# A change to a kernel

A Trainium2 kernel in raw Bass. Each change is traced through the code before it is run; then its result is given, and at the end why.

## The inputs

From the reference program:

~~~python
kernel_name = 'mk_dlrm_tower_d1_rec_r8_baf3f6'
~~~

The reference program's inputs, by name, type and shape:

~~~text
dense_ctx: float32 [512, 16]
ids: int32 [512, 39]
tbl_0: float32 [125000, 16]
tbl_1: float32 [1250, 16]
tbl_2: float32 [125000, 16]
tbl_3: float32 [125000, 16]
tbl_4: float32 [1000, 16]
tbl_5: float32 [1000, 16]
tbl_6: float32 [1000, 16]
tbl_7: float32 [12500, 16]
tbl_8: float32 [125000, 16]
tbl_9: float32 [125000, 16]
tbl_10: float32 [125000, 16]
tbl_11: float32 [1000, 16]
tbl_12: float32 [1250, 16]
tbl_13: float32 [12500, 16]
tbl_14: float32 [125000, 16]
tbl_15: float32 [125000, 16]
tbl_16: float32 [1000, 16]
tbl_17: float32 [1250, 16]
tbl_18: float32 [12500, 16]
tbl_19: float32 [1250, 16]
tbl_20: float32 [1250, 16]
tbl_21: float32 [1250, 16]
tbl_22: float32 [12500, 16]
tbl_23: float32 [125000, 16]
tbl_24: float32 [12500, 16]
tbl_25: float32 [12500, 16]
tbl_26: float32 [1000, 16]
tbl_27: float32 [1250, 16]
tbl_28: float32 [1000, 16]
tbl_29: float32 [12500, 16]
tbl_30: float32 [1000, 16]
tbl_31: float32 [1000, 16]
tbl_32: float32 [125000, 16]
tbl_33: float32 [125000, 16]
tbl_34: float32 [1000, 16]
tbl_35: float32 [1250, 16]
tbl_36: float32 [125000, 16]
tbl_37: float32 [12500, 16]
tbl_38: float32 [12500, 16]
W_top1: float32 [272, 512]
b_top1: float32 [512]
W_top2: float32 [512, 256]
b_top2: float32 [256]
W_top3: float32 [256, 1]
L0_rec_W0: float32 [128, 1521]
L0_rec_W1: float32 [128, 4992]
~~~

## The kernel

This version passes the check below. Parts that the changes do not touch are left out, as marked.

~~~python
from contextlib import ExitStack
import numpy as np
import concourse.bass as bass
from concourse import mybir
F32 = mybir.dt.float32
F32R = mybir.dt.float32r
I32 = mybir.dt.int32
ALU = mybir.AluOpType
ACT = mybir.ActivationFunctionType
P = 128
B, F, D, H = 512, 39, 16, 128
M1, M2, DENSE = 512, 256, 16
TILES = B // P
CB = 512 // D
COLS = P // CB
NG, GB = 4, 8
GF = F + 1
CHUNKS = 6
LEFT = F * (F + 1) // 2 - CHUNKS * P
# ... lines 20 to 27 stand in the diff
def base_fields():
    extra = list(range(LEFT, LEFT + P - 3 * F))
# ... lines 30 to 55 left out
    uses = [("emb", 0), ("base", 0)] if first else [("tr", -1), ("emb", 0), ("base", 0), ("xT", -2)]
# ... lines 57 to 59 left out
T_FIRST, T_LATER, T_END = t_uses(True), t_uses(False), [("tr", -1), ("xT", -2), ("xT", -1)]
BEGIN = -5
# ... lines 62 to 78 stand in the diff
            return ctx.enter_context(nc.sbuf_tensor(name, shape, dt))
        def ps(name, shape):
            return ctx.enter_context(nc.psum_tensor(name, shape, F32))
# ... lines 82 to 89 stand in the diff
        ident_sb = sb("ident_sb", [P, P])
        base_sb = sb("base_sb", [P, 2, 512])
        prod = sb("prod", [P, STEPS, 2, 512])
        prod_hi = sb("prod_hi", [P, STEPS, 2, 512], F32R)
        prod_lo = sb("prod_lo", [P, LAST, 2, 512], F32R)
        w0_hi = sb("w0_hi", [P, CHUNKS + 1, H], F32R)
        w0_lo = sb("w0_lo", [P, CHUNKS, H], F32R)
        w1_sb = sb("w1_sb", [P, F, H])
        x1_sb = sb("x1_sb", [P, 2, 512])
        x1T_hi = sb("x1T_hi", [P, COLS, NG, H], F32R)
        x1T_lo = sb("x1T_lo", [P, COLS, NG, H], F32R)
        e_rows = sb("e_rows", [P, 2, NG, SPLIT])
        e_diag = [sb(f"e_diag{i}", [P, NG, 2, GB, GF], F32R) for i in range(COLS)]
        ones_sb = sb("ones_sb", [P, GB])
        gram_sb = sb("gram_sb", [P, GF, P])
        z1T = sb("z1T", [P, B])
        z2T = sb("z2T", [P, B])
# ... lines 107 to 110 left out
        z_lo = sb("z_lo", [P, 2, E], F32R)
        wt2_sb = sb("wt2_sb", [P, M1 // P, M2])
# ... lines 113 to 119 stand in the diff
        dense3_sb, wt1d3_sb = prod[0:LROWS, LAST, 0, :], prod[0:LROWS, LAST, 1, :]
        wt1_hi, wt1_lo = prod_hi[:, 0, :, :], prod_lo[:, 0, :, :]
# ... lines 122 to 131 left out
        h2_late = x1_sb[:, 1, 0:2 * P].rearrange("p (k n) -> p k n", n=P)
# ... lines 133 to 139 stand in the diff
        h1_ps = [sel_ps[m // 2][:, m % 2, 0:E] for m in range(M1 // P)]
        h2_ps = [x1_ps[:, 0:E], sel_ps[0][:, 0, 0:E]]
        y_ps = sel_ps[0][0:1, 1, :]
        h1_late_ps, h2_late_ps = sel_ps[1][:, 0, :], sel_ps[1][:, 1, 0:M2]
        ids_in = sem("ids_in")
# ... lines 145 to 153 stand in the diff
        w0_ready = sem("w0_ready")
        diag_zero = sem("diag_zero")
        diag_ready = sem("diag_ready")
        emb_hi_done = sem("emb_hi_done")
        emb_lo_done = sem("emb_lo_done")
# ... lines 159 to 172 left out
        z_done = sem("z_done")
        z_taken = sem("z_taken")
# ... lines 175 to 190 left out
        y_done = sem("y_done")
        y_out = sem("y_out")
        block = ctx.enter_context(nc.Block())
        @block.sync
# ... lines 195 to 204 stand in the diff
            sp.dma_start(w1_sb[:, :, :], w1).then_inc(w1_in, 16)
            sp.dma_start(wt1_sb[:, :, :], wt1[0:2 * P, :].rearrange("(k p) n -> p k n", p=P)).then_inc(tower_in, 16)
            sp.dma_start(wt2_sb[:, :, :], wt2.rearrange("(k p) n -> p k n", p=P)).then_inc(tower_in, 16)
            sp.dma_start(wt3_sb[:, :], wt3).then_inc(tower_in, 16)
            sp.dma_start(b1_sb[:, :], b1).then_inc(tower_in, 16)
# ... lines 210 to 251 stand in the diff
                return sel_r[:, c * P:(c + 1) * P]
            def samples(b0, n):
                return embT[:, b0:b0 + n, :].rearrange("p b d -> p (b d)")
# ... lines 255 to 266 stand in the diff
                if q == 3:
                    pe.wait_ge(embT_done, count(tile, 3, 1))
                for k in range(4):
                    mm = nc.tensor.transpose(emb_ps(q)[0:SPLIT, k * P:(k + 1) * P],
                                             emb_split[:, :, 4 * q + k], ident_sb[:, :])
# ... lines 272 to 278 stand in the diff
                t_turn(tile, ("tr", c))
                for g in range(NG):
                    b0 = (c % COLS) * CB + g * GB
# ... lines 282 to 286 left out
            def transpose_x1(tile, c):
                t_turn(tile, ("xT", c))
                pe.wait_ge(x1_taken, count(tile, COLS, c + 1))
                for g in range(NG):
                    mm = nc.tensor.transpose(t_ps[:, g * P:(g + 1) * P], x1_sb[:, c % 2, g * P:(g + 1) * P],
                                             ident_sb[:, :])
# ... lines 293 to 304 stand in the diff
                        mm = nc.tensor.matmul(sel_ps[s % 2][:, a, :], selector(1 + 2 * s + a), column(c),
                                              start=True, stop=True)
                else:
                    mm = nc.tensor.matmul(sel_ps[s % 2][0:LROWS, 0, :], selector(1 + CHUNKS)[:, 0:LROWS],
                                          column(c), start=True, stop=True)
# ... lines 310 to 318 stand in the diff
                    for a in range(2):
                        k = 2 * s + a
                        hi, lo = prod_hi[:, s, a, :], prod_lo[:, s, a, :]
# ... lines 322 to 327 left out
                mm.then_inc(main_done, 1)
            def gram(tile, c, g):
                if g == 0:
# ... lines 331 to 340 stand in the diff
                nc.tensor.matmul(o, x1T_hi[:, c % COLS, g, :], e_hi, start=True, stop=False)
                nc.tensor.matmul(o, x1T_hi[:, c % COLS, g, :], e_lo, start=False, stop=False)
                nc.tensor.matmul(o, x1T_lo[:, c % COLS, g, :], e_hi, start=False, stop=True).then_inc(g_done, 1)
            def layer2(tile, j0, j1):
                if j0 == 0:
                    pe.wait_ge(g_taken, count(tile, SLOTS, 0))
                for j in range(j0, j1):
                    mm = nc.tensor.matmul(z_ps[:, 0:P], w1_sb[:, j, :], gram_sb[:, j, :],
                                          start=(j == 0), stop=(j == F - 1))
                if j1 == F:
                    mm.then_inc(z_done, 1)
# ... lines 352 to 365 left out
            def tower2(m):
# ... lines 367 to 370 left out
                for k in range(M1 // P):
# ... lines 372 to 374 left out
                    mm = nc.tensor.matmul(h2_ps[m], wt2_lo[:, k, cols], h1_hi[:, k, :], start=False,
# ... lines 376 to 382 stand in the diff
                    base_rows(tile, 0)
                    for n in range(3):
                        partners(tile, n)
                for n in steps(tile):
                    c, s = divmod(n, STEPS)
                    if (n + 3 < 0 or not last) and n != -3:
                        partners(tile, n + 3)
                    if n < 0 or not last:
                        main(tile, n)
                    if n == -3 and not last:
                        partners(tile, 0)
                    if n == -4:
                        emb_rows(tile, -1)
                        if not last:
                            for q in range(4):
                                transpose_emb(tile, q)
                    if n == -3 and not last:
                        base_rows(tile, 0)
                    if s == 0 and n >= 0 and not last:
                        base_rows(tile, c + 1)
                    if n in (SLOTS + BEGIN - 1, BEGIN):
                        for g in range(2):
                            gram(tile, *((0, g) if n > 0 else (-4, g + 2)))
                    if n in (-3, -2):
                        for g in range(2):
                            gram(tile, -3, 2 * (n + 3) + g)
                    if 0 <= n < 4 and not first:
                        for i in range(2 * n, 2 * n + 2):
                            gram(tile, i // NG - 2, i % NG)
                    if last and 1 <= n <= M1 // P:
                        tower1(n - 1)
                    if Z_BEGIN <= n < Z_BEGIN + Z_STEPS and not first and not last:
                        j = n - Z_BEGIN
                        layer2(tile, j * F // Z_STEPS, (j + 1) * F // Z_STEPS)
                    if n == -2:
                        transpose_x1(tile, -2)
                    if s == 0 and n >= 0 and not (first and c == 0) and not (last and c > 0):
# ... lines 420 to 437 stand in the diff
                nc.tensor.matmul(o, wt1d3_r[:, cols], dense3_r[:, E:B], start=True, stop=False)
                nc.tensor.matmul(o, wt1_sb[:, 0, cols], z1T[:, E:B], start=False, stop=False)
                mm = nc.tensor.matmul(o, wt1_sb[:, 1, cols], z2T[:, E:B], start=False, stop=True)
            mm.then_inc(h1_late_ps_done, 1)
# ... lines 442 to 455 left out
            mm.then_inc(y_ps_done, 1)
        @block.scalar
        def _(act):
            def copy(o, i):
# ... lines 460 to 469 stand in the diff
                    act.wait_ge(t_full, t_count(tile, ("emb", 0)))
                else:
                    act.wait_ge(emb_turned, count(tile, 3, min(q + 1, 3)))
                done = copy(embT[:, :, 4 * q:4 * q + 4].rearrange("p b d -> p d b"),
                            emb_ps(q)[0:SPLIT, :].rearrange("p (d b) -> p d b", d=4))
# ... lines 475 to 486 stand in the diff
                act.wait_ge(t_full, t_count(tile, ("xT", c)))
                copy(x1T_hi[:, c % COLS, :, :].rearrange("p n h -> p (n h)"), t_ps[:, :]).then_inc(xT_hi_done, 1)
# ... lines 489 to 495 stand in the diff
                else:
                    copy(prod_hi[0:LROWS, s, 0, :], prod[0:LROWS, s, 0, :]).then_inc(hi_done, 1)
            def take_x1(tile, c):
                act.wait_ge(main_done, count(tile, SLOTS, STEPS * (c + 1)))
# ... lines 500 to 514 stand in the diff
                if i == 0:
                    act.wait_ge(tower_in, 5 * 16)
                act.wait_ge(main_done, TILES * SLOTS - 3 + i)
                copy([wt1_hi, wt2_hi][i], [wt1_sb, wt2_sb][i][:, :, :]).then_inc(wt_hi_done, 1)
            def take_h1(m):
                if m == 0:
                    act.wait_ge(main_done, TILES * SLOTS)
                    act.wait_ge(lo_done, TILES * SLOTS)
                act.wait_ge(h1_ps_done, m + 1)
# ... lines 524 to 530 stand in the diff
                        take_embT(tile, q)
                    take_base(tile, 0)
                    products_hi(tile, 0)
                for n in steps(tile):
# ... lines 535 to 570 left out
                    if last and n == 0:
# ... lines 572 to 587 stand in the diff
                relu(h2[:, m, :], h2_ps[m], b2_sb[:, m:m + 1]).then_inc(h2_done, 1)
# ... lines 589 to 591 left out
            act.wait_ge(h2_late_ps_done, 1)
# ... lines 593 to 615 stand in the diff
                    nc.vector.tensor_tensor(prod[:, s, :, :], sel_ps[s % 2][:, :, :], base,
                                            ALU.mult).then_inc(mult_done, 1)
                else:
                    nc.vector.tensor_tensor(prod[0:LROWS, s, 0, :], sel_ps[s % 2][0:LROWS, 0, :],
                                            base_sb[0:LROWS, c % 2, :], ALU.mult).then_inc(mult_done, 1)
# ... lines 621 to 627 stand in the diff
                             prod_hi[:, s, :, :].bitcast(F32)).then_inc(lo_done, 1)
                else:
                    subtract(prod_hi[32:64, s, 0, :], prod[32:64, s, 0, :],
                             prod_hi[32:64, s, 0, :].bitcast(F32)).then_inc(lo_done, 1)
            def take_x1T(tile, c):
                dve.wait_ge(xT_hi_done, count(tile, COLS, c + 1))
                subtract(x1T_lo[:, c % COLS, :, :].rearrange("p n h -> p (n h)"), t_ps[:, :],
# ... lines 635 to 643 stand in the diff
                subtract(z_lo[:, 1, :], z2T[:, 0:E], z_hi[:, 1, :].bitcast(F32)).then_inc(z_ready, 1)
# ... lines 645 to 648 left out
            def h1_low(m):
# ... lines 650 to 656 stand in the diff
                    multiply(tile, 1)
                    products_lo(tile, 0)
                for n in steps(tile):
                    c, s = divmod(n, STEPS)
                    if n + 2 < 0 or not last:
                        multiply(tile, n + 2)
                    if n + 1 < 0 or not last:
                        products_lo(tile, n + 1)
                    if n == BEGIN and not last:
                        split_emb(tile)
                    if n == -1:
                        take_x1T(tile, -2)
                    if s == 1 and n > 0 and not (first and c == 0) and not (last and c > 0):
                        take_x1T(tile, c - 1)
                    if n == Z_BEGIN + Z_STEPS and not first:
                        take_z(tile)
                    if last and n == 0:
                        weights_low(0)
# ... lines 675 to 707 stand in the diff
    partner, left = pair_tables()
    base = base_fields()
    sel = np.zeros((SPLIT, CHUNKS + 2, P), np.float32)
    rows = np.arange(P)
    left_rows = [(r + v, v, w) for r in (0, 32, 64) for v, w in left.items()]
    for s in range(2):
        sel[s * F + np.array(base), 0, rows] = 1
        for c in range(CHUNKS):
# ... lines 716 to 722 stand in the diff
                       + [(p, CHUNKS, i, j) for p, i, j in left_rows]):
        w0a[p, c] = w0[:, i * F + j]
        if i != j:
            w0b[p, c] = w0[:, j * F + i]
    dense, wt1 = np.asarray(inputs["dense_ctx"]), np.asarray(inputs["W_top1"])
    dense3, wt1d3 = np.zeros((LROWS, B), dense.dtype), np.zeros((LROWS, M1), wt1.dtype)
# ... lines 729 to 737 stand in the diff
        "ones_col": (np.arange(P)[:, None] // D == np.arange(GB)[None, :]).astype(np.float32),
# ... lines 739 to 745 left out
        "b1": np.asarray(inputs["b_top1"]).reshape(M1 // P, P).T,
# ... lines 747 to 753 stand in the diff
           for n, a in arrays.items()}
    out = nc.dram_tensor("y_dram", (1, B), F32, kind="ExternalOutput").ap()
    tables = [aps.pop(f"tbl_{f}") for f in range(F)]
    build(nc, tables=tables, out=out, **aps)
    r = run_bass_kernel_spmd(nc, [{f"{n}_dram": a for n, a in arrays.items()}], core_ids=[0])
    return r.results[0]["y_dram"].reshape(B, 1)
~~~

## The check

Each version is built for the chip and then run in the instruction-level simulator with its race detector on. The run must end, and the outputs must be finite and agree with the reference within bounds. A version can fail by a data race, a semaphore race, a deadlock, NaN or inf, wrong values, a read of memory that it has not written, or a refusal by the build. The simulator fills memory that was never written with NaN and refuses most reads of bytes that still belong to an earlier tile. The race detector takes semaphore waits and drains, with what follows from them, as order. Queue order serves between TensorE's matmuls and transposes, except in the row-tile case below; on another engine it does not order a compute instruction's write after an earlier compute instruction's read, whatever the distance. It also counts as data races, when nothing orders them, two engines on one PSUM bank and 32-partition quadrant, reads included; two matmuls from different row tiles of one tiling mode into one bank and quadrant; and two Pool instructions in which different Q7 cores both read or both write the same 16 partitions, the cores being counted from each operand's start partition. A wait on an engine's compute instruction covers its earlier compute instructions. Most reads of SBUF or PSUM bytes last written under another tensor's name are refused, padding included.

## Change 1, to the kernel above

~~~diff
--- before.py
+++ after.py
@@ -20,8 +20,23 @@
 STEPS = 4
 SLOTS = COLS * STEPS
 SPLIT = 2 * F
-PARTS = 3
-PF = F // PARTS
+ROWS_A, ROWS_B = 1000, 1250
+SPAN_A, SPAN_B = 8, 16
+KEYS_A, KEYS_B = ROWS_A // SPAN_A, -(-ROWS_B // SPAN_B)
+SIZES = [125000, 1250, 125000, 125000, 1000, 1000, 1000, 12500, 125000, 125000, 125000, 1000, 1250, 12500,
+         125000, 125000, 1000, 1250, 12500, 1250, 1250, 1250, 12500, 125000, 12500, 12500, 1000, 1250, 1000,
+         12500, 1000, 1000, 125000, 125000, 1000, 1250, 125000, 12500, 12500]
+FIELDS_A = [f for f in range(F) if SIZES[f] == ROWS_A]
+FIELDS_B = [f for f in range(F) if SIZES[f] == ROWS_B]
+ORDER = FIELDS_A + FIELDS_B + [f for f in range(F) if SIZES[f] > ROWS_B]
+NA, NB = len(FIELDS_A), len(FIELDS_B)
+SMALL = NA + NB
+LATE = 4
+B_ROW = 32
+KEY_ROWS = B_ROW + NB
+WA, WB = SPAN_A * D, SPAN_B * D
+PART_ENDS = [SMALL, SMALL + 11, F]
+PARTS = len(PART_ENDS)
 LAST = STEPS - 1
 E = B - P
 LROWS = 96
@@ -62,17 +77,23 @@
 END = 6
 Z_BEGIN, Z_STEPS = 4, 5
 def steps(tile):
-    return range(BEGIN if tile is not None else 0, END if isinstance(tile, int) else SLOTS + BEGIN)
+    return range(BEGIN if tile > 0 else 0, END if tile == TILES else SLOTS + BEGIN)
 def count(tile, per_tile, k):
-    return k if tile is None else tile * per_tile + (per_tile + k)
+    return tile * per_tile + k
 def t_count(tile, use):
-    if tile is None:
+    if tile == 0:
         return T_FIRST.index(use) + 1
+    before = (tile - 1) * len(T_LATER) + len(T_FIRST)
     if use == ("tr", -2):
-        return tile * len(T_LATER) + len(T_FIRST)
-    uses = T_END if isinstance(tile, int) else T_LATER
-    return tile * len(T_LATER) + (len(T_FIRST) + uses.index(use) + 1)
-def build(nc, ids, dense3, sel, ident, ones_col, w0a, w0b, w1, wt1, wt1d3, wt2, wt3, b1, b2, tables, out):
+        return before
+    uses = T_END if tile == TILES else T_LATER
+    return before + uses.index(use) + 1
+def part(p):
+    return (PART_ENDS[p - 1] if p else 0), PART_ENDS[p]
+def looked_up_fields(tile, p):
+    first, end = part(p)
+    return range(max(first, SMALL if tile == 0 else LATE), end)
+def build(nc, ids, keys, small, marks, dense3, sel, ident, ones_col, w0a, w0b, w1, wt1, wt1d3, wt2, wt3, b1, b2, tables, out):
     ctx = ExitStack()
     with ctx:
         def sb(name, shape, dt=F32):
@@ -82,8 +103,7 @@
         def sem(name):
             return ctx.enter_context(nc.semaphore(name))
         ids_sb = sb("ids_sb", [P, TILES * F], I32)
-        idx = sb("idx", [P, F], I32)
-        emb = sb("emb", [P, F * D])
+        emb = sb("emb", [P, TILES, F * D])
         emb_split = sb("emb_split", [P, SPLIT, D])
         embT = sb("embT", [SPLIT, P, D], F32R)
         sel_r = sb("sel_r", [SPLIT, (CHUNKS + 2) * P], F32R)
@@ -113,7 +133,28 @@
         wt3_sb = sb("wt3_sb", [P, M2 // P])
         b1_sb = sb("b1_sb", [P, M1 // P])
         b2_sb = sb("b2_sb", [P, M2 // P])
-        y_sb = sb("y_sb", [1, B])
+        y_sb = e_rows[0:1, :, :, :].rearrange("p c n f -> p (c n f)")[:, 0:B]
+        marks_sb = sb("marks_sb", [P, 2 + SPAN_B])
+        keys_sb = x1_sb[0:KEY_ROWS, 0, :].bitcast(I32)
+        keys_r = embT[0:KEY_ROWS, 0:B // D, :].rearrange("p b d -> p (b d)")
+        rows_r = embT[0:KEY_ROWS, B // D:B // D + 3, :].rearrange("p b d -> p (b d)")
+        place_a = sb("place_a", [P, TILES, NA], I32)
+        place_b = sb("place_b", [P, NB], I32)
+        gram_flat = gram_sb[:, :, :].rearrange("p j b -> p (j b)")
+        prod_hi_flat = prod_hi[:, :, :, :].rearrange("p s a n -> p (s a n)")
+        prod_lo_flat = prod_lo[:, :, :, :].rearrange("p s a n -> p (s a n)")
+        small_sb = gram_flat[0:KEYS_A, 0:NA * WA + NB * WB]
+        picked = gram_flat[:, NA * WA + NB * WB:NA * WA + NB * WB + 1024]
+        masks = gram_flat[:, NA * WA + NB * WB + 1024:]
+        mask_a = masks[:, 0:NA * SPAN_A].rearrange("p (f a) -> p f a", a=SPAN_A)
+        mask_b = masks[:, 128:128 + NB * SPAN_B].rearrange("p (f a) -> p f a", a=SPAN_B)
+        mask_l = masks[:, 256:256 + (TILES - 1) * LATE * SPAN_A].rearrange("p (t f a) -> p t f a", f=LATE, a=SPAN_A)
+        small_hi = prod_hi_flat[0:KEYS_A, 0:NA * WA + NB * WB]
+        small_lo_a = prod_lo_flat[0:KEYS_A, 0:NA * WA]
+        small_lo_b = x1T_hi[0:KEYS_A, :, :, :].rearrange("p c n h -> p (c n h)")
+        hot = x1T_lo[0:KEYS_A, :, :, :].rearrange("p c n h -> p (c n) h")
+        hot_b = prod_lo_flat[0:KEYS_B, NA * WA:NA * WA + (SMALL - 16) * P].rearrange("k (f b) -> k f b", b=P)
+        hot_l = prod_lo_flat[0:KEYS_A, 1536:1536 + LATE * (B - P)].rearrange("k (f b) -> k f b", b=B - P)
         w0a_sb = prod[:, 0, :, :].rearrange("p a n -> p (a n)")[:, 0:(CHUNKS + 1) * H]
         w0b_sb = prod[:, 1, :, :].rearrange("p a n -> p (a n)")[:, 0:(CHUNKS + 1) * H]
         sel_sb = prod[0:SPLIT, 2, :, :].rearrange("p a n -> p (a n)")
@@ -133,7 +174,8 @@
         sel_ps = [ps(f"sel_ps{i}", [P, 2, 512]) for i in range(2)]
         x1_ps = ps("x1_ps", [P, 512])
         t_ps = ps("t_ps", [P, 512])
-        gz_ps = [ps(f"gz_ps{i}", [P, 512]) for i in range(2)]
+        gz_pair = ps("gz_ps", [P, 2, 512])
+        gz_ps = [gz_pair[:, i, :] for i in range(2)]
         z_ps = gz_ps[1]
         def emb_ps(q):
             return [gz_ps[0], gz_ps[1], t_ps, gz_ps[0]][q]
@@ -145,9 +187,18 @@
         consts_in = sem("consts_in")
         w1_in = sem("w1_in")
         tower_in = sem("tower_in")
-        idx_ready = sem("idx_ready")
-        look_up_begun = sem("look_up_begun")
-        looked_up = [sem(f"looked_up{p}") for p in range(PARTS)]
+        keys_in = sem("keys_in")
+        small_in = sem("small_in")
+        looked_up = [[sem(f"looked_up{t}_{p}") for p in range(PARTS)] for t in range(TILES)]
+        rows_ready = sem("rows_ready")
+        keys_ready = sem("keys_ready")
+        spread_done = sem("spread_done")
+        hot_done = sem("hot_done")
+        small_hi_done = sem("small_hi_done")
+        small_ready = sem("small_ready")
+        found_done = sem("found_done")
+        picked_done = sem("picked_done")
+        small_done = sem("small_done")
         sel_ready = sem("sel_ready")
         w0_sum = sem("w0_sum")
         w0_hi_done = sem("w0_hi_done")
@@ -195,10 +246,12 @@
         def _(sp):
             sp.dma_start(ids_sb[:, :].rearrange("p (t f) -> p t f", f=F),
                          ids.rearrange("(t p) f -> p t f", p=P)).then_inc(ids_in, 16)
+            sp.dma_start(keys_sb, keys).then_inc(keys_in, 16)
+            sp.dma_start(marks_sb[:, :], marks).then_inc(keys_in, 16)
+            sp.dma_start(ident_sb[:, :], ident).then_inc(keys_in, 16)
             sp.dma_start(sel_sb, sel).then_inc(consts_in, 16)
             sp.dma_start(w0a_sb, w0a).then_inc(consts_in, 16)
             sp.dma_start(w0b_sb, w0b).then_inc(consts_in, 16)
-            sp.dma_start(ident_sb[:, :], ident).then_inc(consts_in, 16)
             sp.dma_start(ones_sb[:, :], ones_col).then_inc(consts_in, 16)
             sp.dma_start(dense3_sb, dense3).then_inc(consts_in, 16)
             sp.dma_start(wt1d3_sb, wt1d3).then_inc(consts_in, 16)
@@ -210,42 +263,30 @@
             sp.dma_start(b2_sb[:, :], b2).then_inc(tower_in, 16)
             sp.wait_ge(diag_ready, COLS)
             def diagonals(tile):
-                for c in range(0 if tile is None else -1, 0 if isinstance(tile, int) else COLS - 1):
+                for c in range(-1 if tile > 0 else 0, 0 if tile == TILES else COLS - 1):
                     sp.wait_ge(t_free, t_count(tile, ("tr", c)))
                     for g in range(GB):
                         rows = slice(g * D, (g + 1) * D)
                         sp.dma_start(e_diag[c % COLS][rows, :, :, g, 0:F].bitcast(F32),
                                      e_rows[rows, c % 2, :, :].rearrange("p n (s f) -> p n s f", s=2),
                                      ).then_inc(diag_in[c % COLS], 16)
-            diagonals(None)
-            with sp.Fori(0, TILES - 1) as u:
-                diagonals(u)
-            diagonals(TILES - 1)
+            for t in range(TILES + 1):
+                diagonals(t)
             sp.wait_ge(y_done, 1)
-            sp.dma_start(out, y_sb[:, :]).then_inc(y_out, 16)
+            sp.dma_start(out, y_sb).then_inc(y_out, 16)
             sp.wait_ge(y_out, 16)
         @block.gpsimd
         def _(pool):
             pool.wait_ge(ids_in, 16)
             def look_up(tile):
                 for p in range(PARTS):
-                    if tile is None:
-                        rows_of = ids_sb
-                    else:
-                        rows_of = idx
-                        pool.wait_ge(emb_lo_done, tile * PARTS + (p + 1))
-                        nc.gpsimd.tensor_copy(idx[:, p * PF:(p + 1) * PF],
-                                              ids_sb[:, bass.ds((tile + 1) * F + p * PF, PF)]).then_inc(idx_ready, 1)
-                        pool.wait_ge(idx_ready, tile * PARTS + (p + 1))
-                        pool.sem_inc(look_up_begun, 1)
-                    for f in range(p * PF, (p + 1) * PF):
+                    for f in looked_up_fields(tile, p):
                         pool.indirect_dma_start(
-                            emb[:, f * D:(f + 1) * D], None, tables[f],
-                            bass.IndirectOffsetOnAxis(ap=rows_of[:, f:f + 1], axis=0),
-                        ).then_inc(looked_up[p], 16)
-            look_up(None)
-            with pool.Fori(0, TILES - 1) as u:
-                look_up(u)
+                            emb[:, tile, f * D:(f + 1) * D], None, tables[f],
+                            bass.IndirectOffsetOnAxis(ap=ids_sb[:, tile * F + f:tile * F + f + 1], axis=0),
+                        ).then_inc(looked_up[tile][p], 16)
+            for t in range(TILES):
+                look_up(t)
         @block.tensor
         def _(pe):
             def selector(c):
@@ -255,12 +296,12 @@
             def column(c):
                 return samples(c % COLS * CB, CB)
             def t_turn(tile, use):
-                if tile is not None or use != T_FIRST[0]:
+                if tile > 0 or use != T_FIRST[0]:
                     pe.wait_ge(t_free, t_count(tile, use) - 1)
             def transpose_emb(tile, q):
                 if q == 0:
                     pe.wait_ge(emb_lo_done, count(tile, PARTS, PARTS))
-                if q < 2 and tile is not None:
+                if q < 2 and tile > 0:
                     pe.wait_ge(g_taken, count(tile, SLOTS, -3 * NG - 1 + q))
                 if q == 2:
                     t_turn(tile, ("emb", 0))
@@ -272,7 +313,7 @@
                 mm.then_inc(t_full if q == 2 else emb_turned, 1)
             def base_rows(tile, c):
                 t_turn(tile, ("base", c))
-                if tile is None and c == 0:
+                if tile == 0 and c == 0:
                     pe.wait_ge(embT_done, 3)
                 nc.tensor.matmul(t_ps[:, :], selector(0), column(c), start=True, stop=True).then_inc(t_full, 1)
             def emb_rows(tile, c):
@@ -293,12 +334,12 @@
                 mm.then_inc(t_full, 1)
             def partners(tile, n):
                 c, s = divmod(n, STEPS)
-                if tile is not None or n >= 2:
+                if tile > 0 or n >= 2:
                     pe.wait_ge(mult_done, count(tile, SLOTS, n - 1))
                 if n == 0:
                     pe.wait_ge(t_free, t_count(tile, ("emb", 0)))
                     pe.wait_ge(embT_done, count(tile, 3, 3))
-                    if tile is None:
+                    if tile == 0:
                         pe.wait_ge(sel_ready, 1)
                 if s < LAST:
                     for a in range(2):
@@ -310,9 +351,9 @@
                 mm.then_inc(sel_done, 1)
             def main(tile, n):
                 c, s = divmod(n, STEPS)
-                if tile is None and n == 0:
+                if tile == 0 and n == 0:
                     pe.wait_ge(w0_ready, 1)
-                if s == 0 and (tile is not None or c > 0):
+                if s == 0 and (tile > 0 or c > 0):
                     pe.wait_ge(x1_taken, count(tile, COLS, c))
                 pe.wait_ge(lo_done, count(tile, SLOTS, n + 1))
                 if s < LAST:
@@ -331,10 +372,10 @@
                     if c != -3:
                         pe.wait_ge(t_free, t_count(tile, ("xT", c)))
                     pe.wait_ge(diag_in[c % COLS], count(tile, 16 * GB, 16 * GB if c >= 0 else 0))
-                if tile is not None or g > 1:
+                if tile > 0 or g > 1:
                     pe.wait_ge(g_taken, count(tile, SLOTS, NG * c + g - 1))
-                if tile is not None and (c, g) == (0, 1):
-                    pe.wait_ge(z_taken, 2 * tile + 3)
+                if tile > 0 and (c, g) == (0, 1):
+                    pe.wait_ge(z_taken, 2 * tile)
                 o = gz_ps[g % 2][:, 0:GB * GF]
                 e_hi = e_diag[c % COLS][:, g, 0, :, :].rearrange("p b f -> p (b f)")
                 e_lo = e_diag[c % COLS][:, g, 1, :, :].rearrange("p b f -> p (b f)")
@@ -376,7 +417,7 @@
                                           stop=(k == M1 // P - 1))
                 mm.then_inc(h2_ps_done, 1)
             def do_tile(tile):
-                first, last = tile is None, isinstance(tile, int)
+                first, last = tile == 0, tile == TILES
                 if first:
                     for q in range(4):
                         transpose_emb(tile, q)
@@ -420,18 +461,70 @@
                         transpose_x1(tile, c - 1)
                     if s == 2 and n >= 0 and not last:
                         emb_rows(tile, c)
-            pe.wait_ge(consts_in, 7 * 16)
-            do_tile(None)
+            def spread(row, keys, b0, n, o):
+                nc_keys = rows_r[0:KEY_ROWS, row:row + 1].to_broadcast([KEY_ROWS, keys])
+                return nc.tensor.matmul(o[0:keys, 0:n], nc_keys, keys_r[:, b0:b0 + n], start=True, stop=True)
+            def find_a(one_hot, f, o):
+                cols = slice(f * WA, (f + 1) * WA)
+                nc.tensor.matmul(o, one_hot, small_hi[:, cols], start=True, stop=False)
+                return nc.tensor.matmul(o, one_hot, small_lo_a[:, cols], start=False, stop=True)
+            def find_b(k, o):
+                one_hot = hot[0:KEYS_B, NA + k, :] if NA + k < 16 else hot_b[:, NA + k - 16, :]
+                hi = small_hi[0:KEYS_B, NA * WA + k * WB:NA * WA + (k + 1) * WB]
+                nc.tensor.matmul(o, one_hot, hi, start=True, stop=False)
+                return nc.tensor.matmul(o, one_hot, small_lo_b[0:KEYS_B, k * WB:(k + 1) * WB], start=False, stop=True)
+            def small_first():
+                pe.wait_ge(rows_ready, 1)
+                pe.wait_ge(keys_ready, 2)
+                for f in range(NA):
+                    i, at = divmod(f, 8)
+                    o = sel_ps[i][:, at // 4, at % 4 * P:(at % 4 + 1) * P]
+                    mm = spread(f, KEYS_A, 0, P, o)
+                mm.then_inc(spread_done, 1)
+                for k in range(NB):
+                    i, at = divmod(NA + k, 8)
+                    o = sel_ps[i][:, at // 4, at % 4 * P:(at % 4 + 1) * P] if i < 2 else x1_ps[:, at * P:(at + 1) * P]
+                    mm = spread(B_ROW + k, KEYS_B, 0, P, o)
+                mm.then_inc(spread_done, 1)
+                pe.wait_ge(hot_done, 2)
+                pe.wait_ge(small_ready, 1)
+                for f in range(NA):
+                    o = gz_ps[f // 4] if f < 8 else t_ps
+                    mm = find_a(hot[:, f, :], f, o[:, f % 4 * WA:(f % 4 + 1) * WA])
+                    if f in (7, NA - 1):
+                        mm.then_inc(found_done, 1)
+                pe.wait_ge(hot_done, 4)
+                pe.wait_ge(small_ready, 2)
+                for k in range(NB):
+                    o = sel_ps[k // 4][:, k // 2 % 2, k % 2 * WB:(k % 2 + 1) * WB]
+                    mm = find_b(k, o)
+                    if k % 4 == 3:
+                        mm.then_inc(found_done, 1)
+            def small_later():
+                pe.wait_ge(picked_done, 4)
+                for f in range(LATE):
+                    mm = spread(f, KEYS_A, P, B - P, sel_ps[f // 2][:, f % 2, :])
+                    if f % 2 == 1:
+                        mm.then_inc(spread_done, 1)
+                pe.wait_ge(hot_done, 6)
+                for t in range(1, TILES):
+                    o = [gz_ps[0], gz_ps[1], t_ps][t - 1]
+                    for f in range(LATE):
+                        mm = find_a(hot_l[:, f, (t - 1) * P:t * P], f, o[:, f * WA:(f + 1) * WA])
+                    mm.then_inc(found_done, 1)
+            small_first()
+            small_later()
+            pe.wait_ge(picked_done, 4 + TILES - 1)
+            pe.wait_ge(consts_in, 6 * 16)
+            do_tile(0)
             pe.wait_ge(w1_in, 16)
-            with pe.Fori(0, TILES - 1) as u:
-                do_tile(u)
-            end = TILES - 1
-            do_tile(end)
-            layer2(end, 0, F)
+            for t in range(1, TILES + 1):
+                do_tile(t)
+            layer2(TILES, 0, F)
             pe.wait_ge(tower_in, 5 * 16)
             for m in range(M2 // P):
                 tower2(m)
-            pe.wait_ge(z_taken, 2 * TILES + 1)
+            pe.wait_ge(z_taken, 2 * TILES)
             for m in range(M1 // P):
                 o = h1_late_ps[:, m * P:(m + 1) * P]
                 cols = slice(m * P, (m + 1) * P)
@@ -460,10 +553,13 @@
                 return nc.scalar.activation(o, i, ACT.Copy)
             def split_emb(tile):
                 for p in range(PARTS):
-                    act.wait_ge(looked_up[p], count(tile, 16 * PF, 16 * PF))
-                    fields = slice(p * PF, (p + 1) * PF)
-                    copy(emb_split[:, fields, :].bitcast(F32R),
-                         emb[:, p * PF * D:(p + 1) * PF * D].rearrange("p (f d) -> p f d", d=D),
+                    first, end = part(p)
+                    if tile == 0 and p == 0:
+                        act.wait_ge(small_done, 4 + TILES - 1)
+                    if looked_up_fields(tile, p):
+                        act.wait_ge(looked_up[tile][p], 16 * len(looked_up_fields(tile, p)))
+                    copy(emb_split[:, first:end, :].bitcast(F32R),
+                         emb[:, tile, first * D:end * D].rearrange("p (f d) -> p f d", d=D),
                          ).then_inc(emb_hi_done, 1)
             def take_embT(tile, q):
                 if q == 2:
@@ -475,12 +571,12 @@
                 done.then_inc(t_free if q == 2 else embT_done, 1)
             def take_base(tile, c):
                 act.wait_ge(t_full, t_count(tile, ("base", c)))
-                if tile is not None or c >= 2:
+                if tile > 0 or c >= 2:
                     act.wait_ge(mult_done, count(tile, SLOTS, STEPS * (c - 1)))
                 copy(base_sb[:, c % 2, :], t_ps[:, :]).then_inc(t_free, 1)
             def take_emb_rows(tile, c):
                 act.wait_ge(t_full, t_count(tile, ("tr", c)))
-                if tile is not None or c > 1:
+                if tile > 0 or c > 1:
                     act.wait_ge(diag_in[(c - 2) % COLS], count(tile, 16 * GB, 0 if c <= 1 else 16 * GB))
                 copy(e_rows[:, c % 2, :, :].rearrange("p n f -> p (n f)"), t_ps[:, 0:NG * SPLIT]).then_inc(t_free, 1)
             def take_x1T(tile, c):
@@ -489,7 +585,7 @@
             def products_hi(tile, n):
                 s = n % STEPS
                 act.wait_ge(mult_done, count(tile, SLOTS, n + 1))
-                if tile is not None or n >= STEPS:
+                if tile > 0 or n >= STEPS:
                     act.wait_ge(main_done, count(tile, SLOTS, n - STEPS + 1))
                 if s < LAST:
                     copy(prod_hi[:, s, :, :], prod[:, s, :, :]).then_inc(hi_done, 1)
@@ -500,15 +596,15 @@
                 copy(x1_sb[:, c % 2, :], x1_ps[:, :]).then_inc(x1_taken, 1)
             def take_gram(tile, c, g):
                 act.wait_ge(g_done, count(tile, SLOTS, NG * c + g + 1))
-                if c == -4 and g == 0:
-                    act.wait_ge(z_taken, 2 * tile + 1)
+                if c == -4 and g == 0 and tile > 1:
+                    act.wait_ge(z_taken, 2 * (tile - 1))
                 b0 = (c % COLS) * CB + g * GB
                 copy(gram_sb[:, :, b0:b0 + GB].rearrange("p j b -> p b j"),
                      gz_ps[g % 2][:, 0:GB * GF].rearrange("p (b j) -> p b j", b=GB)).then_inc(g_taken, 1)
             def relu(o, i, bias):
                 return nc.scalar.activation(o, i, ACT.Relu, bias=bias)
             def z_high():
-                act.wait_ge(z_taken, 2 * (TILES - 1) + 1)
+                act.wait_ge(z_taken, 2 * (TILES - 1))
                 copy(z_hi[:, 0, :], z1T[:, 0:E])
                 copy(z_hi[:, 1, :], z2T[:, 0:E]).then_inc(z_hi_done, 1)
             def weights_high(i):
@@ -524,7 +620,7 @@
                 relu(h1[:, m, :], h1_ps[m], b1_sb[:, m:m + 1])
                 relu(h1_hi[:, m, :], h1_ps[m], b1_sb[:, m:m + 1]).then_inc(h1_hi_done, 1)
             def do_tile(tile):
-                first, last = tile is None, isinstance(tile, int)
+                first, last = tile == 0, tile == TILES
                 if first:
                     split_emb(tile)
                     for q in range(4):
@@ -572,16 +668,24 @@
                         z_high()
                     if last and 2 <= n < 2 + M1 // P:
                         take_h1(n - 2)
-            act.wait_ge(consts_in, 7 * 16)
+            act.dma_start(small_sb, small).then_inc(small_in, 16)
+            act.wait_ge(keys_in, 3 * 16)
+            copy(rows_r[:, 0:KEY_ROWS], ident_sb[0:KEY_ROWS, 0:KEY_ROWS]).then_inc(rows_ready, 1)
+            act.wait_ge(small_in, 16)
+            copy(small_hi[:, 0:NA * WA], small_sb[:, 0:NA * WA]).then_inc(small_hi_done, 1)
+            copy(small_hi[:, NA * WA:], small_sb[:, NA * WA:]).then_inc(small_hi_done, 1)
+            act.wait_ge(consts_in, 6 * 16)
             copy(dense3_r[:, :], dense3_sb)
             copy(wt1d3_r[:, :], wt1d3_sb).then_inc(dense_hi_done, 1)
             act.wait_ge(w0_sum, 1)
             copy(w0_hi[:, :, :].rearrange("p k h -> p (k h)"), w0a_sb).then_inc(w0_hi_done, 1)
-            do_tile(None)
-            with act.Fori(0, TILES - 1) as u:
-                do_tile(u)
-            end = TILES - 1
-            do_tile(end)
+            for i in range(COLS):
+                for g in range(NG):
+                    zeros = nc.scalar.activation(e_diag[i][:, g, :, :, :].rearrange("p s b f -> p (s b f)"),
+                                                 marks_sb[:, 0:1].to_broadcast([P, 2 * GB * GF]), ACT.Copy, scale=0.0)
+                zeros.then_inc(diag_zero, 1)
+            for t in range(TILES + 1):
+                do_tile(t)
             weights_high(1)
             for m in range(M2 // P):
                 act.wait_ge(h2_ps_done, m + 1)
@@ -593,23 +697,24 @@
             for m in range(M2 // P):
                 relu(h2_late[:, m, :], h2_late_ps[:, m * P:(m + 1) * P], b2_sb[:, m:m + 1]).then_inc(h2_late_done, 1)
             act.wait_ge(y_ps_done, 1)
-            copy(y_sb[:, :], y_ps).then_inc(y_done, 1)
+            copy(y_sb, y_ps).then_inc(y_done, 1)
         @block.vector
         def _(dve):
             def subtract(o, whole, hi):
                 return nc.vector.tensor_tensor(o, whole, hi, ALU.subtract)
             def split_emb(tile):
                 for p in range(PARTS):
+                    first, end = part(p)
                     dve.wait_ge(emb_hi_done, count(tile, PARTS, p + 1))
-                    subtract(emb_split[:, F + p * PF:F + (p + 1) * PF, :],
-                             emb[:, p * PF * D:(p + 1) * PF * D].rearrange("p (f d) -> p f d", d=D),
-                             emb_split[:, p * PF:(p + 1) * PF, :]).then_inc(emb_lo_done, 1)
+                    subtract(emb_split[:, F + first:F + end, :],
+                             emb[:, tile, first * D:end * D].rearrange("p (f d) -> p f d", d=D),
+                             emb_split[:, first:end, :]).then_inc(emb_lo_done, 1)
             def multiply(tile, n):
                 c, s = divmod(n, STEPS)
                 dve.wait_ge(sel_done, count(tile, SLOTS, n + 1))
                 if s == 0:
                     dve.wait_ge(t_free, t_count(tile, ("base", c)))
-                if tile is not None or n >= STEPS:
+                if tile > 0 or n >= STEPS:
                     dve.wait_ge(hi_done, count(tile, SLOTS, n - STEPS + 1))
                 if s < LAST:
                     base = base_sb[:, c % 2, :].unsqueeze(1).to_broadcast([P, 2, 512])
@@ -621,7 +726,7 @@
             def products_lo(tile, n):
                 s = n % STEPS
                 dve.wait_ge(hi_done, count(tile, SLOTS, n + 1))
-                if tile is not None or n >= STEPS:
+                if tile > 0 or n >= STEPS:
                     dve.wait_ge(main_done, count(tile, SLOTS, n - STEPS + 1))
                 if s < LAST:
                     subtract(prod_lo[:, s, :, :], prod[:, s, :, :],
@@ -635,9 +740,10 @@
                          x1T_hi[:, c % COLS, :, :].rearrange("p n h -> p (n h)").bitcast(F32)).then_inc(t_free, 1)
             def take_z(tile):
                 dve.wait_ge(g_taken, count(tile, SLOTS, 0))
-                nc.vector.tensor_copy(z1T[:, bass.ds(tile * P, P)], gram_sb[:, F, :]).then_inc(z_taken, 1)
-                dve.wait_ge(z_done, tile + 1)
-                nc.vector.tensor_copy(z2T[:, bass.ds(tile * P, P)], z_ps[:, 0:P]).then_inc(z_taken, 1)
+                done = slice((tile - 1) * P, tile * P)
+                nc.vector.tensor_copy(z1T[:, done], gram_sb[:, F, :]).then_inc(z_taken, 1)
+                dve.wait_ge(z_done, tile)
+                nc.vector.tensor_copy(z2T[:, done], z_ps[:, 0:P]).then_inc(z_taken, 1)
             def z_low():
                 dve.wait_ge(z_hi_done, 1)
                 subtract(z_lo[:, 0, :], z1T[:, 0:E], z_hi[:, 0, :].bitcast(F32))
@@ -650,7 +756,7 @@
                 dve.wait_ge(h1_hi_done, m + 1)
                 subtract(h1_lo[:, m, :], h1[:, m, :], h1_hi[:, m, :].bitcast(F32)).then_inc(h1_lo_done, 1)
             def do_tile(tile):
-                first, last = tile is None, isinstance(tile, int)
+                first, last = tile == 0, tile == TILES
                 if first:
                     split_emb(tile)
                     multiply(tile, 0)
@@ -675,33 +781,120 @@
                         z_low()
                     if last and 2 <= n < 2 + M1 // P:
                         h1_low(n - 2)
-            for i in range(COLS):
-                nc.vector.memset(e_diag[i][:, :, :, :, :].bitcast(F32), 0.0).then_inc(diag_zero, 1)
-            dve.wait_ge(consts_in, 7 * 16)
+            def equal(o, i, mark):
+                return nc.vector.tensor_scalar(o, i, mark, None, ALU.is_equal)
+            def mask(o, places, n, span):
+                a = places.unsqueeze(2).to_broadcast([P, n, span])
+                b = marks_sb[:, 2:2 + span].unsqueeze(1).to_broadcast([P, n, span])
+                return nc.vector.tensor_tensor(o, a, b, ALU.is_equal)
+            def pick(o, found, masks, n, span):
+                keep = picked[:, 0:n * span * D]
+                nc.vector.tensor_tensor(keep.rearrange("p (k d) -> p k d", d=D), found,
+                                        masks.unsqueeze(2).to_broadcast([P, n * span, D]), ALU.mult
+                                        ).then_inc(picked_done, 1)
+            def gather(o, n, span, k):
+                dve.wait_ge(picked_done, k)
+                keep = picked[:, 0:n * span * D].rearrange("p (f a d) -> p f d a", f=n, d=D)
+                nc.vector.tensor_reduce(o, keep, mybir.AxisListType.X, ALU.add).then_inc(small_done, 1)
+            def keys():
+                dve.wait_ge(keys_in, 3 * 16)
+                nc.vector.tensor_scalar(keys_sb[0:B_ROW, :], keys_sb[0:B_ROW, :], -SPAN_A, None, ALU.bitwise_and)
+                nc.vector.tensor_scalar(keys_sb[B_ROW:KEY_ROWS, :], keys_sb[B_ROW:KEY_ROWS, :], -SPAN_B, None,
+                                        ALU.bitwise_and).then_inc(keys_ready, 1)
+                dve.wait_ge(keys_ready, 1)
+                nc.vector.tensor_copy(keys_r[:, :], keys_sb).then_inc(keys_ready, 1)
+            def places():
+                dve.wait_ge(ids_in, 16)
+                by_tile = ids_sb[:, :].rearrange("p (t f) -> p t f", f=F)
+                nc.vector.tensor_scalar(place_a[:, :, :], by_tile[:, :, 0:NA], SPAN_A - 1, None, ALU.bitwise_and)
+                nc.vector.tensor_scalar(place_b[:, :], by_tile[:, 0, NA:SMALL], SPAN_B - 1, None,
+                                        ALU.bitwise_and).then_inc(keys_ready, 1)
+                dve.wait_ge(keys_ready, 3)
+                mask(mask_a[:, :, :], place_a[:, 0, :], NA, SPAN_A)
+                mask(mask_b[:, :, :], place_b[:, :], NB, SPAN_B)
+                for t in range(1, TILES):
+                    m = mask(mask_l[:, t - 1, :, :], place_a[:, t, 0:LATE], LATE, SPAN_A)
+                m.then_inc(keys_ready, 1)
+            def hot_first():
+                dve.wait_ge(spread_done, 1)
+                equal(hot[:, 0:8, :].rearrange("k f b -> k (f b)"), sel_ps[0][0:KEYS_A, :, :].rearrange("k a n -> k (a n)"),
+                      marks_sb[0:KEYS_A, 0:1]).then_inc(hot_done, 1)
+                equal(hot[:, 8:NA, :].rearrange("k f b -> k (f b)"), sel_ps[1][0:KEYS_A, 0, 0:(NA - 8) * P],
+                      marks_sb[0:KEYS_A, 0:1]).then_inc(hot_done, 1)
+                dve.wait_ge(spread_done, 2)
+                b = sel_ps[1][0:KEYS_B, :, :].rearrange("k a n -> k (a n)")
+                equal(hot[0:KEYS_B, NA:16, :].rearrange("k f b -> k (f b)"), b[:, (NA - 8) * P:],
+                      marks_sb[0:KEYS_B, 1:2]).then_inc(hot_done, 1)
+                equal(hot_b.rearrange("k f b -> k (f b)"), x1_ps[0:KEYS_B, 0:(SMALL - 16) * P],
+                      marks_sb[0:KEYS_B, 1:2]).then_inc(hot_done, 1)
+            def small_low(i):
+                cols = [slice(0, NA * WA), slice(NA * WA, NA * WA + NB * WB)][i]
+                dve.wait_ge(small_hi_done, i + 1)
+                subtract([small_lo_a, small_lo_b][i], small_sb[:, cols], small_hi[:, cols].bitcast(F32)).then_inc(small_ready, 1)
+            def pick_first():
+                def fields(f, n):
+                    return emb[:, 0, f * D:(f + n) * D].rearrange("p (f d) -> p f d", d=D)
+                def masks_of(m, f, n):
+                    return m[:, f:f + n, :].rearrange("p f a -> p (f a)")
+                def by_place(x):
+                    return x.rearrange("p (k d) -> p k d", d=D)
+                dve.wait_ge(keys_ready, 4)
+                dve.wait_ge(found_done, 1)
+                pick(None, by_place(gz_pair[:, :, :].rearrange("p a n -> p (a n)")), masks_of(mask_a, 0, 8), 8, SPAN_A)
+                gather(fields(0, 8), 8, SPAN_A, 1)
+                dve.wait_ge(found_done, 2)
+                dve.wait_ge(small_done, 1)
+                pick(None, by_place(t_ps[:, 0:(NA - 8) * WA]), masks_of(mask_a, 8, NA - 8), NA - 8, SPAN_A)
+                gather(fields(8, NA - 8), NA - 8, SPAN_A, 2)
+                for i in range(2):
+                    dve.wait_ge(found_done, 3 + i)
+                    dve.wait_ge(small_done, 2 + i)
+                    pick(None, by_place(sel_ps[i][:, :, :].rearrange("p a n -> p (a n)")),
+                         masks_of(mask_b, 4 * i, 4), 4, SPAN_B)
+                    gather(fields(NA + 4 * i, 4), 4, SPAN_B, 3 + i)
+            def hot_later():
+                for i in range(2):
+                    dve.wait_ge(spread_done, 3 + i)
+                    equal(hot_l[:, 2 * i:2 * i + 2, :], sel_ps[i][0:KEYS_A, :, 0:B - P],
+                          marks_sb[0:KEYS_A, 0:1]).then_inc(hot_done, 1)
+            def pick_later():
+                for t in range(1, TILES):
+                    dve.wait_ge(found_done, 4 + t)
+                    dve.wait_ge(small_done, 3 + t)
+                    found = [gz_ps[0], gz_ps[1], t_ps[:, :]][t - 1]
+                    pick(None, found.rearrange("p (k d) -> p k d", d=D),
+                         mask_l[:, t - 1, :, :].rearrange("p f a -> p (f a)"), LATE, SPAN_A)
+                    gather(emb[:, t, 0:LATE * D].rearrange("p (f d) -> p f d", d=D), LATE, SPAN_A, 4 + t)
+            keys()
+            places()
+            hot_first()
+            small_low(0)
+            small_low(1)
+            pick_first()
+            hot_later()
+            pick_later()
+            dve.wait_ge(consts_in, 6 * 16)
             nc.vector.tensor_copy(sel_r[:, :], sel_sb).then_inc(sel_ready, 1)
             nc.vector.tensor_tensor(w0a_sb, w0a_sb, w0b_sb, ALU.add).then_inc(w0_sum, 1)
             dve.wait_ge(dense_hi_done, 1)
             subtract(dense3_r[32:64, :], dense3_sb[32:64, :], dense3_r[32:64, :].bitcast(F32))
             subtract(wt1d3_r[64:96, :], wt1d3_sb[64:96, :],
                      wt1d3_r[64:96, :].bitcast(F32)).then_inc(dense_ready, 1)
+            dve.wait_ge(w0_hi_done, 1)
+            n = CHUNKS * H
+            subtract(w0_lo[:, :, :].rearrange("p k h -> p (k h)"), w0a_sb[:, 0:n],
+                     w0_hi[:, 0:CHUNKS, :].rearrange("p k h -> p (k h)").bitcast(F32))
+            subtract(w0_hi[64:96, CHUNKS, :], w0a_sb[64:96, n:n + H],
+                     w0_hi[64:96, CHUNKS, :].bitcast(F32)).then_inc(w0_ready, 1)
             dve.wait_ge(diag_zero, COLS)
             for i in range(COLS):
                 for g in range(NG):
                     last = nc.vector.tensor_copy(e_diag[i][:, g, 0, :, F], ones_sb[:, :])
                 last.then_inc(diag_ready, 1)
-            dve.wait_ge(w0_hi_done, 1)
-            n = CHUNKS * H
-            subtract(w0_lo[:, :, :].rearrange("p k h -> p (k h)"), w0a_sb[:, 0:n],
-                     w0_hi[:, 0:CHUNKS, :].rearrange("p k h -> p (k h)").bitcast(F32)).then_inc(z_taken, 1)
-            subtract(w0_hi[64:96, CHUNKS, :], w0a_sb[64:96, n:n + H],
-                     w0_hi[64:96, CHUNKS, :].bitcast(F32)).then_inc(w0_ready, 1)
-            do_tile(None)
-            with dve.Fori(0, TILES - 1) as u:
-                do_tile(u)
-            end = TILES - 1
-            do_tile(end)
+            for t in range(TILES + 1):
+                do_tile(t)
             weights_low(1)
-            take_z(end)
+            take_z(TILES)
 def kernel(**inputs):
     import concourse.bacc as bacc
     from concourse.bass_utils import run_bass_kernel_spmd
@@ -716,7 +909,7 @@
             sel[s * F + np.array(partner[c]), 1 + c, rows] = 1
         for p, _, w in left_rows:
             sel[s * F + w, 1 + CHUNKS, p] = 1
-    w0 = np.asarray(inputs["L0_rec_W0"])
+    w0 = np.asarray(inputs["L0_rec_W0"]).reshape(H, F, F)[:, ORDER][:, :, ORDER].reshape(H, F * F)
     w0a = np.zeros((P, CHUNKS + 1, H), w0.dtype)
     w0b = np.zeros((P, CHUNKS + 1, H), w0.dtype)
     for p, c, i, j in ([(p, c, base[p], partner[c][p]) for c in range(CHUNKS) for p in range(P)]
@@ -729,9 +922,27 @@
     for r in (0, 32, 64):
         dense3[r:r + DENSE] = dense.T
         wt1d3[r:r + DENSE] = wt1[2 * P:]
-    w1 = np.asarray(inputs["L0_rec_W1"]).reshape(H, H, F).transpose(1, 2, 0)
+    w1 = np.asarray(inputs["L0_rec_W1"]).reshape(H, H, F)[:, :, ORDER].transpose(1, 2, 0)
+    ids = np.asarray(inputs["ids"])[:, ORDER]
+    keys = np.zeros((KEY_ROWS, B), ids.dtype)
+    keys[0:NA], keys[B_ROW:] = ids[:, 0:NA].T, ids[:, NA:SMALL].T
+    small = np.zeros((KEYS_A, NA * WA + NB * WB), np.float32)
+    for i, f in enumerate(ORDER[0:SMALL]):
+        table = np.asarray(inputs[f"tbl_{f}"])
+        if i < NA:
+            small[:, i * WA:(i + 1) * WA] = table.reshape(KEYS_A, WA)
+        else:
+            padded = np.zeros((KEYS_B * SPAN_B, D), table.dtype)
+            padded[0:ROWS_B] = table
+            at = NA * WA + (i - NA) * WB
+            small[0:KEYS_B, at:at + WB] = padded.reshape(KEYS_B, WB)
+    marks = np.zeros((P, 2 + SPAN_B), np.float32)
+    marks[:, 0], marks[:, 1], marks[:, 2:] = SPAN_A * np.arange(P), SPAN_B * np.arange(P), np.arange(SPAN_B)
     arrays = {
-        "ids": np.asarray(inputs["ids"]),
+        "ids": ids,
+        "keys": keys,
+        "small": small,
+        "marks": marks,
         "dense3": dense3,
         "sel": sel.reshape(SPLIT, -1),
         "ident": np.eye(P, dtype=np.float32),
@@ -747,7 +958,7 @@
         "b2": np.asarray(inputs["b_top2"]).reshape(M2 // P, P).T,
     }
     for f in range(F):
-        arrays[f"tbl_{f}"] = np.asarray(inputs[f"tbl_{f}"])
+        arrays[f"tbl_{f}"] = np.asarray(inputs[f"tbl_{ORDER[f]}"])
     arrays = {n: np.ascontiguousarray(a) for n, a in arrays.items()}
     nc = bacc.Bacc("TRN2", target_bir_lowering=False, num_devices=1)
     aps = {n: nc.dram_tensor(f"{n}_dram", a.shape, mybir.dt.from_np(a.dtype), kind="ExternalInput").ap()
~~~

### Trace

1. The diff, in order.
- Constants: `SIZES`, `ORDER`, `PART_ENDS`, spans and key counts.
- Helpers: tiles are plain integers 0 to `TILES`; `count` and `t_count` change form.
- Buffers: `emb` gains a tile dimension; `idx` goes; `y_sb` becomes a view of `e_rows`; new views lie over `x1_sb`, `embT`, `gram_sb`, `prod_hi`, `prod_lo`, `x1T_hi` and `x1T_lo`.
- PSUM: `gz_ps` becomes one pair tensor.
- Semaphores: `keys_in` to `small_done` are new; `looked_up` is one per tile and part.
- SP: new loads, `ident` moved to `keys_in`, loops unrolled. Pool: direct lookups.
- PE: `small_first`, `small_later`. ACT: `small` load, splits, `e_diag` zeroing. DVE: keys, masks, one-hot comparisons, picks, gathers; the `z_taken` increment in the setup goes.
- Host: fields permuted, `keys`, `small`, `marks` built.

2. Constants. Size 1000 occurs at fields 4, 5, 6, 11, 16, 26, 28, 30, 31, 34, so `NA` = 10. Size 1250 occurs at 1, 12, 17, 19, 20, 21, 27, 35, so `NB` = 8 and `SMALL` = 18. `KEYS_A` = 125, `KEYS_B` = 79, `WA` = 128, `WB` = 256, `KEY_ROWS` = 40. The parts end at 18, 29 and 39.

3. Do the views fit? `gram_sb` has 40 * 128 = 5120 elements: small takes 0 to 3328, `picked` 3328 to 4352, and masks have 768, of which 256 + 96 = 352 are used. `prod_lo` has 3 * 1024 = 3072: `small_lo_a` 0 to 1280, `hot_b` 1280 to 1536, `hot_l` 1536 to 3072. `small_lo_b` needs 2048 and `x1T_hi` has 4 * 4 * 128 = 2048. `hot` has 16 rows of 128. All fit, without overlap between live views.

4. Does the removal of the setup `z_taken` increment leave a count short? Formerly PE waited on `2 * tile + 3` with tile starting at 0; now tile is one greater, and one increment is gone: old 2(t-1)+3 = 2t+1, less one is 2t. `take_gram` formerly waited for 2(t-1)+1; now 2(t-1), skipped at tile 1 where it would be zero. The end wait is `2 * TILES`, and four `take_z` calls give 8. The counts agree.

5. Lookups: can a part be split too early? Tile 0 part 0 looks up `range(18, 18)`, so no lookup wait; ACT waits `small_done` 7 instead. Gathers give 4 in `pick_first` and 3 in `pick_later`, total 7. Tile 1 part 0 looks up fields 4 to 17, and its first four were gathered before 7 was reached. Each semaphore has one tile's increments and waits for the full 16 times the number of fields. That closes.

6. Keys: DVE masks rows 0 to 31 and 32 to 39 in place after `keys_in` 48, the second instruction increments `keys_ready` to 1, and DVE waits before the copy to `keys_r`, which makes 2. PE waits `rows_ready` 1 and `keys_ready` 2. Every byte of `keys_r` and of `rows_r[:, 0:40]` is written under its own tensor. Start partition 32 is a quadrant start. Masked keys are multiples of 8 or 16 up to 1248, which have few significant bits.

7. Does the small phase deadlock? PE gives `spread_done` 1 and 2 without waiting for DVE. DVE gives `hot_done` 1 to 4 and then `small_ready` 1 and 2, which need only ACT. PE gives `found_done` at f = 7, f = 9, k = 3, k = 7: four. DVE's picks give `picked_done` 4, PE's `small_later` starts, spreads give `spread_done` 3 and 4, DVE gives `hot_done` 6, and three more finds follow. No cycle.

8. Now the PSUM banks of the first spreads. Each `sel_ps[i]` is [P, 2, 512] fp32, so each index of its middle dimension is one 2 KiB bank. A fields f = 0 to 7 write `sel_ps[0]`, both banks. For f = 8 and 9, `divmod` gives i = 1, at = 0 and 1, so `sel_ps[1][:, 0, 0:256]`. Then `mm.then_inc(spread_done, 1)`.

9. The B spreads follow at once. For k = 0, `divmod(10, 8)` = (1, 2): the target is `sel_ps[1][:, 0, 256:384]`. For k = 1 it is `sel_ps[1][:, 0, 384:512]`. k = 2 to 5 fill bank 1 of that tensor, and k = 6 and 7 go to `x1_ps`. So k = 0 and 1 share the bank of f = 8 and 9, in partitions 0 to 78, thus quadrants 0 to 2.

10. Does DVE touch that bank meanwhile? `hot_first` waits `spread_done` 1, reads `sel_ps[0]`, then reads `sel_ps[1][0:KEYS_A, 0, 0:(NA - 8) * P]`, partitions 0 to 124 of the same bank. Its wait for `spread_done` 2 comes only after that second `equal`.

11. Is there an order in either direction? For the PE write before the read, DVE would need `spread_done` 2 first, and it waits only for 1. For the read before the write, PE would need `hot_done` 2, and its first wait on `hot_done` stands after all B spreads. PE's earlier waits, `rows_ready` 1 and `keys_ready` 2, precede the read on DVE. Nothing orders the matmuls of k = 0 and 1 against that read. The columns are disjoint, but the Trainium skill's PSUM page says a TensorE write and a VectorE read collide by bank and quadrant, disjoint columns included. This stays open and is a bank conflict.

12. Remaining places. Find B matmuls overwrite `sel_ps` after `hot_done` 4, which covers those reads. Later spreads and finds wait for `picked_done` 4, which covers the picks' reads of `gz_ps`, `t_ps` and `sel_ps`. Each reuse of `picked` waits for the preceding `small_done`. `gz_pair` gives the first pick a contiguous two-bank read after `found_done` 1, while PE writes `t_ps`, another bank. These close.

13. Operands: the picks have one PSUM input and one SBUF input starting at partition 0; the gathers read SBUF with three free dimensions. The integer `bitwise_and` with immediates -8 and -16 is in raw-bit mode, where the Trainium skill's page on DVE scalar operands says an immediate is a raw pattern; how the builder encodes them is not printed, so no fault is drawn from it.

14. Weighing: shapes, counts and later reuses close. The conflict in `sel_ps[1]` bank 0 between the B spreads k = 0, 1 and the second `equal` is unordered on every schedule and comes very early in the run. The forecast is a data race through a PSUM bank conflict.

Verdict before the run: it fails with a data race (chance of passing: 7 in 100).

### Result

The version failed with a data race.

~~~text
PsumBankConflict: PSUM bank conflict (core 0): DVE READ(sel_ps1) and the earlier PE WRITE(sel_ps1) both use PSUM bank 2, partitions 0-31, and nothing orders them: the earlier instruction is PE instruction #12 and engine DVE is only synchronized with PE instructions through #10.
Prior Instruction I-612 :  PE Matmult out=[dt.float32@sel_ps1_set+384:[[1024, 79], [1, 128]]] in=[dt.float32r@embT_set:[[2048, 40], [1, 128]], dt.float32r@embT_set+545:[[2048, 40], [0, 79]]] start_tensor_calc=True stop_tensor_calc=True tile_size=(64, 128) tile_position=(0, 0) 
Current Instruction I-2713 : DVE TensorScalarPtr out=[dt.float32r@x1T_lo_set+1024:[[2048, 125], [1, 256]]] in=[dt.float32@sel_ps1_set:[[1024, 125], [1, 256]], dt.float32@marks_sb_set:[[18, 125], [1, 1]]] op0=AluOpType.is_equal reverse0=False op1=AluOpType.bypass reverse1=False apply_transpose=False is_tensor_scalar_addr=False is_scalar_tensor_tensor=False is_tensor_tensor_scan=False negate_second_output=False  update:S[hot_done]++1
  F
~~~

## Trying a fix

Steps 9 to 11 found this. PE #12 is the spread for k = 1 at `sel_ps1` offset 384. DVE I-2713 is the second `equal`, held only by `spread_done` 1, hence PE #10. That read needs the wait for 2, which already stands one instruction too late.

~~~diff
--- before.py
+++ after.py
@@ -820,7 +820,7 @@
                 equal(hot[:, 0:8, :].rearrange("k f b -> k (f b)"), sel_ps[0][0:KEYS_A, :, :].rearrange("k a n -> k (a n)"),
                       marks_sb[0:KEYS_A, 0:1]).then_inc(hot_done, 1)
+                dve.wait_ge(spread_done, 2)
                 equal(hot[:, 8:NA, :].rearrange("k f b -> k (f b)"), sel_ps[1][0:KEYS_A, 0, 0:(NA - 8) * P],
                       marks_sb[0:KEYS_A, 0:1]).then_inc(hot_done, 1)
-                dve.wait_ge(spread_done, 2)
                 b = sel_ps[1][0:KEYS_B, :, :].rearrange("k a n -> k (a n)")
                 equal(hot[0:KEYS_B, NA:16, :].rearrange("k f b -> k (f b)"), b[:, (NA - 8) * P:],
~~~

All 18 first spreads are then over before DVE reads `sel_ps[1]`; the first `equal` reads only `sel_ps[0]`, which no B spread touches. PE gives `spread_done` 2 without waiting for `hot_done`, so no cycle arises, and every count stays the same. The remaining bank reuses in the printed code close. The risk is a later fault that this early stop hid, in integer masking, mixed-type comparison or left-out lines. Chance of passing: 82 in 100.

The patched version passed the check.

The run confirms that with `spread_done` 2 awaited before the second `equal` no conflict remains and the outputs agree; the patched version was not run on a chip. The patch cures the fault. It gives up the overlap of that `equal` with the B spreads, also those of k = 2 to 7, which write other banks. The first `equal` still needs only `spread_done` 1. The run showed no other place to mend.

## Why change 1 failed

The deciding rule is in the check, and the Trainium skill's PSUM page states it for the chip: a TensorE write and a VectorE read on one bank and quadrant collide even at disjoint columns, giving status 1004 and mostly wrong read data. A chip would be harmed when the two overlap in time. Nothing protected these lines before the change, which brought in both the spreads and the comparisons.

The trace in hindsight. The forecast was right. Steps 8 to 11 decided it, with the right columns, bank and missing waits, and they hold. Step 7 is wrong where it says that PE gives `spread_done` 1 and 2 without waiting for DVE: PE first waits for `keys_ready` 2, which DVE's `keys()` gives, as steps 6 and 11 say. `keys()` waits only for `keys_in` and its own first increment, so there is still no cycle. In step 3, 352 is where the masks end; 80 + 128 + 96 = 304 of these elements are used, and the fit holds. Step 4 holds too: the printed old code has `2 * (TILES - 1) + 1` and `2 * tile + 1` with tile one lower, and 2(t-1)+1 less the removed increment is 2(t-1). Step 13 left the encoding of the negative `bitwise_and` immediates open; the patched version keeps those lines and passed, so they do no harm in the simulator.

To carry over. When PE results for several consumers are packed into PSUM, check by bank and quadrant, not by column: a matmul issued after the awaited increment that writes a bank and quadrant which the consumer reads must be ordered with that read, before it or after it.
